# Rescheduling of the per-batch token transposes, value projections and key projections across PSUM banks in the attention loop

A Trainium2 kernel in raw Bass, reviewed for correctness before it was run.

## The reference

~~~python
import numpy as np
import jax
import jax.numpy as jnp
def _softmax(x, axis=-1):
    return jax.nn.softmax(x, axis=axis)
def _gelu(x):
    return jax.nn.gelu(x, approximate=True)
def _silu(x):
    return jax.nn.silu(x)
def _sigmoid(x):
    return jax.nn.sigmoid(x)
def _layernorm(x, axis=-1, eps=1e-05):
    m = jnp.mean(x, axis=axis, keepdims=True)
    v = jnp.var(x, axis=axis, keepdims=True)
    return (x - m) / jnp.sqrt(v + eps)
def _scatter_add(tgt, idx, src, axis=0):
    return tgt.at[idx].add(src)
def _segment_sum(src, seg, n):
    return jax.ops.segment_sum(src, seg, n)
kernel_name = 'mk_xattn_ffn_d1_seqx_r4_6f6e0c'
def setup_inputs(seed: int=0):
    np.random.seed(seed)
    _w = jnp.asarray
    def _rec_inputs():
        import jax
        import jax.numpy as jnp
        _rk = jax.random.key(seed)
        x = 7.22e-05 + 1 * jax.random.normal(jax.random.fold_in(_rk, 1), (8, 512, 512), jnp.float32)
        _lenS = 512 - jax.random.randint(jax.random.fold_in(_rk, 7), (8,), 0, max(1, 512 // 4) + 1, jnp.int32)
        _lenS2 = 1601 - jax.random.randint(jax.random.fold_in(_rk, 8), (8,), 0, max(1, 1601 // 4) + 1, jnp.int32)
        _ctx_512P = jax.random.normal(jax.random.fold_in(_rk, 11), (8, 16, 128), jnp.float32)
        _ctx_512c = jax.random.dirichlet(jax.random.fold_in(_rk, 511), 0.3 * jnp.ones((16,), jnp.float32), (8, 1601))
        _ctx_512t = jnp.einsum('bsk,bkd->bsd', _ctx_512c, _ctx_512P)
        _ctx_512t = _ctx_512t * jax.lax.rsqrt(jnp.mean(jnp.square(_ctx_512t)) + 1e-12) * 0.953939
        ctx_512 = -0.000514642 + 1.00011 * (_ctx_512t + 0.3 * jax.random.normal(jax.random.fold_in(_rk, 611), (8, 1601, 128), jnp.float32))
        return (x, ctx_512)
    x, ctx_512 = _rec_inputs()
    def _L0_xattn_setup():
        import jax, jax.numpy as jnp
        import numpy as np
        B, S, H, NH, L = (2, 512, 512, 16, 128)
        HD = H // NH
        key = jax.random.key(seed)
        k1, k2, k3, k4, k5 = jax.random.split(key, 5)
        scale = 0.02
        return {'q': jax.random.normal(k1, (B, S, H), dtype=jnp.float32), 'latent_kv': jax.random.normal(k2, (B, S, L), dtype=jnp.float32), 'Wq': jax.random.normal(k3, (H, H), dtype=jnp.float32) * scale, 'Wkv_expand': jax.random.normal(k4, (2 * H, L), dtype=jnp.float32) * scale, 'Wout': jax.random.normal(k5, (H, H), dtype=jnp.float32) * scale}
    _L0_xattn_all = _L0_xattn_setup()
    _L0_xattn_in = {k: v for k, v in _L0_xattn_all.items() if k in ('Wq', 'Wkv_expand', 'Wout')}
    del _L0_xattn_all
    def _L0_ffn_setup():
        import jax, jax.numpy as jnp
        import numpy as np
        TOP_K = 2
        key = jax.random.key(seed)
        k1, k2, k3, k4, k5 = jax.random.split(key, 5)
        B, S, H, O, E = (2, 256, 512, 512, 8)
        hidden_states = jax.random.normal(k1, (B, S, H), dtype=jnp.float32)
        router_w = jax.random.normal(k2, (O * E, H), dtype=jnp.float32) * 0.02
        router_b = jnp.zeros((O * E,), dtype=jnp.float32)
        expert_w = jax.random.normal(k3, (E, O, H), dtype=jnp.float32) * 0.02
        expert_b = jnp.zeros((E, O), dtype=jnp.float32)
        return {'hidden_states': hidden_states, 'router_w': router_w, 'router_b': router_b, 'expert_w': expert_w, 'expert_b': expert_b}
    _L0_ffn_all = _L0_ffn_setup()
    _L0_ffn_in = {k: v for k, v in _L0_ffn_all.items() if k in ('router_w', 'router_b', 'expert_w', 'expert_b')}
    del _L0_ffn_all
    return {'x': x, 'ctx_512': ctx_512, 'L0_xattn_Wq': _L0_xattn_in['Wq'], 'L0_xattn_Wkv_expand': _L0_xattn_in['Wkv_expand'], 'L0_xattn_Wout': _L0_xattn_in['Wout'], 'L0_ffn_router_w': _L0_ffn_in['router_w'], 'L0_ffn_router_b': _L0_ffn_in['router_b'], 'L0_ffn_expert_w': _L0_ffn_in['expert_w'], 'L0_ffn_expert_b': _L0_ffn_in['expert_b']}
def reference(x, ctx_512, L0_xattn_Wq, L0_xattn_Wkv_expand, L0_xattn_Wout, L0_ffn_router_w, L0_ffn_router_b, L0_ffn_expert_w, L0_ffn_expert_b):
    import jax
    import jax.numpy as jnp
    def _L0_xattn_ref(q, latent_kv, Wq, Wkv_expand, Wout):
        import jax, jax.numpy as jnp
        import numpy as np
        B, S, H, NH, L = (2, 512, 512, 16, 128)
        HD = H // NH
        b, sq, _ = q.shape
        sk = latent_kv.shape[1]
        qp = q @ Wq.T
        kv = latent_kv @ Wkv_expand.T
        k, v = jnp.split(kv, 2, axis=-1)
        qh = qp.reshape(b, sq, NH, HD).transpose(0, 2, 1, 3)
        kh = k.reshape(b, sk, NH, HD).transpose(0, 2, 1, 3)
        vh = v.reshape(b, sk, NH, HD).transpose(0, 2, 1, 3)
        inv_sqrt_d = 1.0 / jnp.sqrt(jnp.float32(HD))
        scores = jnp.einsum('bhqd,bhkd->bhqk', qh, kh) * inv_sqrt_d
        causal = jnp.tril(jnp.ones((sq, sk), dtype=bool))
        scores = jnp.where(causal, scores, jnp.finfo(scores.dtype).min)
        attn = jax.nn.softmax(scores, axis=-1)
        out = jnp.einsum('bhqk,bhkd->bhqd', attn, vh)
        out = out.transpose(0, 2, 1, 3).reshape(b, sq, H)
        return out @ Wout.T
    def _L0_ffn_ref(hidden_states, router_w, router_b, expert_w, expert_b):
        import jax, jax.numpy as jnp
        import numpy as np
        TOP_K = 2
        B, S, H = hidden_states.shape
        E, O, _ = expert_w.shape
        T = B * S
        h = hidden_states.reshape(T, H)
        logits = (h @ router_w.T + router_b).reshape(T, O, E)
        probs = jax.nn.softmax(logits.astype(jnp.float32), axis=-1)
        w, sel = jax.lax.top_k(probs, TOP_K)
        w = w / jnp.sum(w, axis=-1, keepdims=True)
        w = w.astype(h.dtype)
        t_idx = jnp.arange(T)[:, None, None]
        c = jnp.zeros((T, E), dtype=h.dtype).at[t_idx, sel].add(w)
        expert_out = jnp.einsum('th,eoh->teo', h, expert_w) + expert_b[None, :, :]
        final = jnp.einsum('te,teo->to', c, expert_out)
        return final.reshape(B, S, O)
    x = x + _L0_xattn_ref(_layernorm(x, axis=-1), ctx_512, L0_xattn_Wq, L0_xattn_Wkv_expand, L0_xattn_Wout)
    x = x + _L0_ffn_ref(_layernorm(x, axis=-1), L0_ffn_router_w, L0_ffn_router_b, L0_ffn_expert_w, L0_ffn_expert_b)
    return x
_drawn_inputs = setup_inputs
def setup_inputs(seed=0):
    import zlib
    import numpy as np
    out = dict(_drawn_inputs(seed))
    spreads = {'L0_ffn_router_b': (0.0, 0.1), 'L0_ffn_expert_b': (0.0, 0.1)}
    factors = {'L0_xattn_Wq': 22.881}
    for name, (base, spread) in spreads.items():
        noise = np.random.default_rng([zlib.crc32(name.encode()), seed]).standard_normal(out[name].shape)
        drawn = base * np.exp(spread * noise) if base else spread * noise
        out[name] = jnp.asarray(drawn.astype(out[name].dtype))
    for name, factor in factors.items():
        out[name] = (out[name] * factor).astype(out[name].dtype)
    return out
~~~

## The kernel before

This version passed the check below.

Parts that the change does not touch are left out, as marked.

~~~python
from contextlib import ExitStack
import concourse.bass as bass
from concourse import mybir
ALU = mybir.AluOpType
ACT = mybir.ActivationFunctionType
F32 = mybir.dt.float32
F32R = mybir.dt.float32r
BF16 = mybir.dt.bfloat16
AX_X = mybir.AxisListType.X
P = 128
B, S, H = 8, 512, 512
NH, HD = 16, 32
KC = H // P
QB = S // P
HC = P // HD
NE, O = 8, 512
ND = NE - 1
NT = B * S // P
NB = B * KC
UNITS = QB * 2
LEAD = 3
AHEAD = 3
STACK = 3 * HD
SHIFT_ROWS = 2
STACK_DMAS = 3 * HC // 2
SCALE = float(HD) ** -0.5
EPS = 1e-5
MASKED = -1e30
def build(nc, x, ctxT, wqT, wkvT, woT, routerT, router_b, expertT, expert_b, out):
    ctx = ExitStack()
    with ctx:
        def sem(name):
            return ctx.enter_context(nc.semaphore(name))
# ... lines 34 to 76 left out
        QH, QL, KH, KL = range(4)
# ... lines 78 to 119 left out
        EARLY = 3
# ... lines 121 to 151 left out
        x1 = nc.dram_tensor("x1", [NT * P, H], F32, kind="Internal").ap()
        lg_all = nc.dram_tensor("lg_all", [NT * P, ND * O], F32, kind="Internal").ap()
        w_fix = nc.dram_tensor("w_fix", [NE, H, O], F32, kind="Internal").ap()
        rows_neg = nc.dram_tensor("rows_neg", [NE, KC * O], F32, kind="Internal").ap()
        rows_less = nc.dram_tensor("rows_less", [ND, O], F32, kind="Internal").ap()
        rows_bias = nc.dram_tensor("rows_bias", [ND, O], F32, kind="Internal").ap()
        hT_all = nc.dram_tensor("hT_all", [NT * P, 2 * H], F32, kind="Internal").ap()
        pairs = [ctx.enter_context(nc.psum_tensor(f"pair{i}", [P, 2, 512], F32)) for i in range(2)]
        ps = [ctx.enter_context(nc.psum_tensor(f"ps{i}", [P, 512], F32)) for i in range(4, 8)]
# ... lines 161 to 190 left out
        COUNTS = NE
        SUMS = NE - 1
        FIRSTS = (NE - 1) * 3
        FIRST_GROUPS = ((1, 2), (3, 4), (5, 6), (7,))
        STEPS = 5
        PIECES = 6
        PER_ROUTE = 4
        PER_EXPERT = 3
        FIRST = 3
        FIRST_ORDER = [(0, 0), (0, 1), (1, 0), (1, 1), (0, 2), (1, 2)]
        FIRST_ORDER += [(k, i) for k in range(2, ND) for i in range(FIRST)]
        FIRST_POST = 4
        ROUTED = (NT - 1 - FIRST_POST) * PER_ROUTE
        FINISHING = NT * PIECES + PIECES
# ... lines 205 to 220 left out
            return ap.bitcast(F32)
        def three(pe, dst, lh, ll, rh, rl, start, stop):
            pe.matmul(dst, lh, rh, start=start, stop=False)
            pe.matmul(dst, lh, rl, start=False, stop=False)
            return pe.matmul(dst, ll, rh, start=False, stop=stop)
        def target(c, v):
            k = v + LEAD
            return 1 + k // UNITS, k % UNITS
        def masked(c, v, last):
            return v in (3, 4) or c == 0 and v > 4 and not last
        def out_bank(i, last):
            return i % 2 if last else 0
        def block_of(v):
            return QB - 1 - v // 2
        def both_heads(bank, w):
            return bank[:, 0:2 * w].rearrange("p (j w) -> p j w", j=2)
        def first_pass_of(v):
            return both_heads(s_ps[:, v % 2], P) if v >= UNITS - 2 else s_ps
        def second_pass_of(v):
            return both_heads(e_ps[:, v % 2], S - v // 2 * P) if v >= UNITS // 2 else e_ps
        TURN = 5
        LAST = 7
        QUERY = {0: 0, 2: 1, 3: 2, 4: 3}
        VALUE = {0: 0, 2: 1, 3: 2, 4: 3}
        SUMMED = 1
        STATISTICS = ((2, 0), (2, 1), (3, 0), (3, 1))
        NORMALISED = ((2, 7), (3, 1), (3, 3), (3, 7))
        WARMING = (16, 2, 3, 3)
        LAST_GROUP = {3: 0, 5: 1, 7: 2}
        TURNED = {6: (0, 1), 7: (2, 3)}
        OUT_BUF = (0, 1, 2, 0)
        def inverted_step(c, first):
            return 1 if c == 1 and not first else 2
        def refined_step(c, first):
            return inverted_step(c, first) + 1
        def scaled_step(c, first):
            return inverted_step(c, first) + 2
        SPLIT = {(3, 5): 0, (3, 6): 1, (0, 1): -2, (0, 6): -1}
        SPLIT_LAST = {(3, 0): 0, (3, 2): 1, (0, 1): -2, (0, 6): -1}
        ADDS = 2 * (QB - 1)
        def key_bank(c):
            return 0 if c == 0 else 1
        def key_step(c):
            return 5 if c == 0 else 6
        OUT_STEPS = (((1, 0), (1, 1), (1, 2), (1, 3)), ((1, 5), (1, 6), (1, 7), (2, 0)),
                     ((2, 2), (2, 3), (2, 4), (2, 5)), ((3, 0), (3, 2), (3, 3), (3, 5)))
        RESIDUALS = ((1, 4), (2, 1), (2, 7), (3, 7))
        OUT_FIRST_LAST = ((1, 0), (1, 4), (2, 0), (2, 4))
        def key_rest(c):
            return {0: (0, 5), 1: (1, 7), 2: (2, 7), 3: (3, 7)}[c]
        FIX_EXPERT = 1
        EXPERT_FIXES = 2 * NE
        FIXED = ((2, 0), (2, 1), (3, 0), (3, 1), (3, 2), (3, 3))
        FIXES = 5
        FIX_EARLY = {(3, 0): tuple((0, q) for q in range(FIXES)),
                     (3, 4): tuple((1, q) for q in range(FIXES - 1))}
        def out_block(c, v, last):
            if not last:
                for i, steps in enumerate(OUT_STEPS):
                    if (c, v) in steps:
# ... lines 281 to 286 left out
            return None
        def summed_block(c, v, last):
            if not last:
                return RESIDUALS.index((c, v)) if (c, v) in RESIDUALS else None
            step = c * UNITS + v
            at = out_block(step // UNITS, step % UNITS, last)
            return at[0] if at and at[1] == KC - 1 else None
        SLOTS = {"ln": QB, "ln2": 2}
        NORMED = {"ln": "xn_ok", "ln2": "hn_ok"}
# ... lines 296 to 302 left out
        PREPARED = 16 * (2 + KC)
        RAW_BASE = routerT[:, 0, :].rearrange("(c p) o -> p c o", p=P)
# ... lines 305 to 310 left out
        FIRST_STACKS = ("first", "second", "third")
        STACK_SP = ((0, 1), (0, 2), (0, 0), (2, 1), (2, 2), (2, 0))
        STACK_ACT = ((1, 2), (1, 0), (1, 1), (3, 2), (3, 0), (3, 1))
        FIRST_STEPS = (0, 2, 4, 6, 1, 3, 5, 7)
        STACK_SECOND = ((0, 0), (1, 1), (0, 2), (1, 0), (0, 1), (1, 2), (2, 0), (3, 1), (2, 2), (3, 0), (2, 1), (3, 2))
# ... lines 316 to 325 left out
        FIRST_X = ("x0_in", "x1_in", "x2_in", "x_in")
        KEYS, VALUES = slice(0, H), slice(H, 2 * H)
        CHUNK0, CHUNK1, CHUNKS = slice(0, P), slice(P, 2 * P), slice(2 * P, H)
        WQ_ROWS = wqT.rearrange("(c p) n -> p c n", p=P)
        block = ctx.enter_context(nc.Block())
        @block.sync
        def _(sp):
            for i in range(QB):
                sp.dma_start(xt[:, i, :], x[i * P:(i + 1) * P, :]).then_inc(s[FIRST_X[i]], 16)
            sp.dma_start(ctx_raw[:], ctxT[0:P, :]).then_inc(s["ctx_in"], 16)
            sp.dma_start(wq_raw[:, :, CHUNK0], WQ_ROWS[:, :, CHUNK0]).then_inc(s["wq0_in"], 16)
# ... lines 337 to 353 left out
            def load_x(b):
                sp.wait_ge(s["xT_mm"], b * QB)
                sp.dma_start(xt[:], tokens(x, b)).then_inc(s["x_in"], 16)
            def block(ap, b, i):
                return ap[b * S + i * P:b * S + (i + 1) * P, :]
# ... lines 359 to 526 left out
        def _(pe):
            def freed(task, k):
                for name in {"Q": ("q_hi", "q_lo"), "K": ("k_hi", "k_lo"), "V": ("v_ok",),
                             "LNT": ("xT_hi", "xT_lo"), "WO": ("x1_ok",)}[task]:
                    pe.wait_ge(s[name], k + 1)
            def norm_turn(g, i, bank):
                pe.wait_ge(s["xn_ok"], g + 1)
                for k in range(KC):
                    mm = pe.transpose(bank[:, k * P:(k + 1) * P], xt[:, i, k * P:(k + 1) * P], ident[:])
                mm.then_inc(s["xT_mm"], 1)
            def queries(n, c, k, bank=j_ps[1]):
                if c == 0 and k == 0:
                    pe.wait_ge(s["xT_hi"], n + QB)
                    pe.wait_ge(s["xT_lo"], n + QB)
                cols = slice(c * P, (c + 1) * P)
                mm = three(pe, bank[:], wq_h[:, k, cols], wq_l[:, k, cols], xnT_h[:, k, :], xnT_l[:, k, :],
                           k == 0, k == KC - 1)
                if k == KC - 1:
                    mm.then_inc(s["q_mm"], 1)
            def keys(c, b, bank):
                if c == 0:
                    pe.wait_ge(s["ctx_split"], (b + 1) * 2)
                cols = slice(c * P, (c + 1) * P)
                three(pe, bank[:], wkv_h[:, cols], wkv_l[:, cols], ctx_h[:], ctx_l[:], True, True)\
                    .then_inc(s["k_mm"], 1)
            def values(kb, bank=j_ps[0]):
                rows = slice(kb * P, (kb + 1) * P)
                three(pe, bank[:], ctx_h[:, rows], ctx_l[:, rows], wkv_h[:, H:2 * H], wkv_l[:, H:2 * H],
                      True, True)\
                    .then_inc(s["v_mm"], 1)
            def project_out(b, i, c, bank):
                rows = slice(i * P, (i + 1) * P)
                mm = three(pe, j_ps[bank][:], oT_h[:, c, rows], oT_l[:, c, rows], wo_h[:, c, :], wo_l[:, c, :],
                           c == 0, c == KC - 1)
                if c == KC - 1:
# ... lines 562 to 589 left out
            def turn_maxima(n, c):
                pe.wait_ge(s["negmax"], (n + 1) * UNITS * 2)
                if some(n - 1):
                    pe.wait_ge(s["refined"], 2 * (n - 1))
                pe.transpose(r_ps, nmax[:, c % 2, :], ident[:]).then_inc(s["turned"], 1)
            def shifted_scores(n, c, v, final=False):
                u = n * UNITS + v
# ... lines 597 to 618 left out
            def values_of(n, c, b, kb):
                pe.wait_ge(s["causal"], n * UNITS + 2 * kb + 2)
                pe.wait_ge(s["v_ok"], b * QB + kb + 1)
                if kb == 0:
                    if some(n):
                        pe.wait_ge(s["o_ok"], n)
                for hh in range(HC):
                    h = c * HC + hh
# ... lines 627 to 631 left out
            def first_sums(n, turned):
                if turned:
                    pe.wait_ge(s["nm_hi"], n + 2)
                    pe.wait_ge(s["nm_lo"], n + 2)
                for hh in range(HC):
                    mm = pe.matmul(d_ps[hh * HD:(hh + 1) * HD, 0:P], ones[:], pT[0][:, hh, 0:P],
# ... lines 638 to 695 left out
            for half in range(2):
                pe.wait_ge(s["xT_hi"], 2 * half + 2)
                pe.wait_ge(s["xT_lo"], 2 * half + 2)
                part = slice(half * 2 * P, (half + 1) * 2 * P)
                for k in range(KC):
# ... lines 701 to 741 left out
            for v in range(LEAD):
                scores(1, 1, v, (0, 1) if v < LEAD - 1 else (0,))
                if v < LEAD - 1:
                    warm((6, 3)[v], o_ps[:, 0:P])
            pe.wait_ge(s["st_ones"], KC)
            def body(b, first, more, further):
                last = not more
                held = [("K", b * KC + AHEAD - 1), ("Q", b * KC + AHEAD - 1)]
                def take(bank, task, k):
                    freed(*held[bank])
                    held[bank] = (task, k)
                for c in range(KC):
                    n = b * KC + c
                    ahead = more or c == 0
                    def project(v):
                        i, chunk = out_block(c, v, last)
                        if i == 0:
                            pe.wait_ge(s["o_hi"], (b - 1) * KC + chunk + 1)
                            pe.wait_ge(s["o_lo"], (b - 1) * KC + chunk + 1)
                        if chunk == 0:
                            take(out_bank(i, last), "WO", (b - 1) * QB + i)
                        project_out(b - 1, i, chunk, out_bank(i, last))
                    def turn_tokens(i):
                        take(1 - i % 2, "LNT", (b + 1) * QB + i)
                        norm_turn((b + 1) * QB + i, i, j_ps[1 - i % 2])
                    if first and c == 1:
                        pe.wait_ge(s["wo_hi"], 2)
                        pe.wait_ge(s["wo_lo"], 1)
                    for v in range(UNITS):
                        out = not first and out_block(c, v, last) is not None
                        final = last and c == KC - 1
                        shifted_scores(n, c, v, final)
                        g, vv = target(c, v - 1)
                        if not masked((c if v else c - 1) % KC, (v - 1) % UNITS, last) and (more or c + g < KC):
                            scores(n + g, (c + g) % KC, vv, (1,))
                        if c == 0 and v in VALUE and not first:
                            take(0, "V", b * QB + VALUE[v])
                            values(VALUE[v])
                        if v in QUERY and ahead:
                            if QUERY[v] == 0:
                                take(1, "Q", n + AHEAD)
                            queries(n + AHEAD, (c + AHEAD) % KC, QUERY[v])
                        if v == SUMMED and not (first and c == 0):
                            finish_group(n - 1, (c - 1) % KC, b if c else b - 1)
                        if final and v in LAST_GROUP:
                            last_group(LAST_GROUP[v])
                        if v == key_step(c) and ahead:
                            take(key_bank(c), "K", n + AHEAD)
                            keys((c + AHEAD) % KC, b if c == 0 else b + 1, j_ps[key_bank(c)])
                        if c == 0 and more:
                            for i in TURNED.get(v, ()):
                                turn_tokens(i)
                        if v == LAST and not final:
                            values_of(n, c, b, 0)
                            first_sums(n, more or c < KC - 1)
                            values_of(n, c, b, 1)
                        if out:
                            project(v)
                        g, vv = target(c, v)
                        if more or c + g < KC:
                            if masked(c, v, last):
                                scores(n + g, (c + g) % KC, vv, mask=True)
                            else:
                                scores(n + g, (c + g) % KC, vv, (0,))
                        if v == TURN and (more or c < KC - 1):
                            turn_maxima(n + 1, c + 1)
            def epilogue():
                last_group(QB - 1)
                pe.wait_ge(s["exps"], NB * UNITS)
                for i in range(QB):
                    for c in range(KC - 1):
                        project_last(i, c)
                turn_block(0, 0)
                for i in range(QB):
                    project_last(i, KC - 1)
# ... lines 817 to 836 left out
            def first_three():
                for n, (k, i) in enumerate(FIRST_ORDER):
# ... lines 839 to 844 left out
                    if n < 2:
                        pe.wait_ge(s["refined"], 2 * (NB - 1 + n))
                    elif n < 2 + QB:
                        pe.wait_ge(s["x1_ok"], (B - 1) * QB + n - 1)
# ... lines 849 to 903 left out
        def _(act):
# ... lines 905 to 910 left out
            def hi_router(k):
# ... lines 912 to 914 left out
                act.wait_ge(s["fw_fix"], (k + 1) * FIXES)
                act.activation(w_h[:, k], w_raw[:, k], ACT.Copy).then_inc(s["fw_hi"], 1)
            def hi_weight(dst, src, loaded, done):
                act.wait_ge(s[loaded], 16)
                act.activation(dst, src, ACT.Copy).then_inc(s[done], 1)
            def turned_tokens(g, i, bank):
                act.wait_ge(s["xT_mm"], g + 1)
                act.activation(xnT_h[:, :, i * P:(i + 1) * P], bank[:].rearrange("p (k q) -> p k q", k=KC), ACT.Copy)\
                    .then_inc(s["xT_hi"], 1)
            def hi_of(n, part, name, bank):
                act.wait_ge(s[name + "_mm"], n + 1)
                if not isinstance(n, int) or n >= 3:
                    stacked = 0 if isinstance(n, int) and n == 3 else n - 1
                    wait_stacked(act, stacked, 0)
                    wait_stacked(act, stacked, 1)
                act.activation(heads_of(n)[:, part], bank[:], ACT.Copy, scale=SCALE if name == "q" else 1.0)\
                    .then_inc(s[name + "_hi"], 1)
            def hi_shift(n):
                act.wait_ge(s["turned"], n + 1)
                if some(n * (16 * SHIFT_ROWS)):
                    act.wait_ge(s["rows_in"], n * (16 * SHIFT_ROWS))
                act.activation(nm_h[0:HC * QB, :], r_ps, ACT.Copy).then_inc(s["nm_hi"], 1)
            def hi_outputs(n, c, b):
                act.wait_ge(s["o_ok"], n + 1)
                if c == 0 and some(b * QB):
                    act.wait_ge(s["wo_mm"], b * QB)
                act.activation(oT_h[:, c, :], o_sb[OUT_BUF[c]][:], ACT.Copy).then_inc(s["o_hi"], 1)
            def inverse(n, c, totals=d_ps):
                act.wait_ge(s["summed"], n + 1)
                before = n - (0, 3, 3, 2)[c]
# ... lines 945 to 951 left out
            def norm_tokens(g, i):
                act.wait_ge(s["ln_nb"], g + 1 - QB)
                act.activation(xt[:, i, :], xt[:, i, :], ACT.Identity, scale=rstd[:, i:i + 1], bias=nmean[:, i:i + 1])\
                    .then_inc(s["xn_ok"], 1)
            act.preload_act_table_set("natural_log_exp_and_others")
            def shift_ones(k):
# ... lines 958 to 977 left out
            def first_values(kb, bank):
                act.wait_ge(s["v_mm"], kb + 1)
                act.activation(v_sb[:, kb, :], bank[:], ACT.Copy).then_inc(s["v_ok"], 1)
            turned_tokens(0, 0, first_x_ps[0])
            act.wait_ge(s["ctx_in"], 16)
            act.activation(ctx_h[:], ctx_raw[:], ACT.Copy).then_inc(s["ctx_split"], 1)
            hi_weight(wkv_h[:, KEYS], wkv_raw[:, KEYS], "wk_in", "wk_hi")
            turned_tokens(1, 1, first_x_ps[1])
# ... lines 986 to 1009 left out
            act.wait_ge(s["prep_in"], 5 * 16)
            act.activation(neg_expert[0:NE, :], neg_expert[0:NE, :], ACT.Copy, scale=-1.0).then_inc(s["prep_ok"], 1)
            for name in ("wk_lo", "wq0_lo", "wq1_lo", "wq_lo", "wv_lo"):
                act.wait_ge(s[name], 1)
            def body(b, first, more, further):
                last = not more
                for c in range(KC):
                    n = b * KC + c
                    ahead = more or c == 0
                    for v in range(UNITS):
                        u = n * UNITS + v
                        kb, pair = v // 2, 2 * (v % 2)
                        if first and c == 0 and v == 2:
                            act.wait_ge(s["wo_lo"], 1)
                        src = (s_ps if v % 2 else e_ps) if last and c == KC - 1 else second_pass_of(v)
                        act.wait_ge(s["shifted"], u + 1)
                        if some(n):
                            act.wait_ge(s["pv"], (n - 1) * QB + kb + 1)
                            act.wait_ge(s["added"], (n - 1) * ADDS + max(v - 1, v % 2 + 1))
                        act.activation(pT[kb][:, pair:pair + 2, :], src[:, :, 0:S - kb * P], ACT.Exp, bias=zero[:])\
                            .then_inc(s["exps"], 1)
                        if c == 0 and v in VALUE and not first:
                            kv = VALUE[v]
                            act.wait_ge(s["v_mm"], b * QB + kv + 1)
                            if some(b):
                                act.wait_ge(s["pv"], (b * KC - 1) * QB + kv + 1)
                            act.activation(v_sb[:, kv, :], j_ps[0][:], ACT.Copy).then_inc(s["v_ok"], 1)
                        if QUERY.get(v) == KC - 1 and ahead:
                            hi_of(n + AHEAD, QH, "q", j_ps[1])
                        if c == 0 and more:
                            for i in TURNED.get(v, ()):
                                turned_tokens((b + 1) * QB + i, i, j_ps[1 - i % 2])
                        if v == key_step(c) and ahead:
                            hi_of(n + AHEAD, KH, "k", j_ps[key_bank(c)])
                        if v == TURN and (more or c < KC - 1):
                            hi_shift(n + 1)
                        split = SPLIT_LAST if last else SPLIT
                        if (c, v) in split and not (first and c == 0):
                            d = split[c, v]
                            if first:
                                act.wait_ge(s["prep_out"], PREPARED)
                            hi_outputs(n - c + d, d % KC, b if d >= 0 else b - 1)
                        if v == inverted_step(c, first) and not (first and c == 0):
                            if first and c == 2:
                                act.wait_ge(s["prep_out"], PREPARED)
                            inverse(n - 1, (c - 1) % KC)
                        if last and (c, v) in FIXED:
                            load_router(FIXED.index((c, v)))
                        if (c, v) in NORMALISED and further:
# ... lines 1059 to 1068 left out
            def hi_block(t, i):
                act.wait_ge(s["hT_mm"], t + 1)
                if t >= FIRST:
                    act.wait_ge(s["lg_mm"], FIRST_ORDER.index((ND - 1, 1)) + 1 if t == FIRST else (t - 1) * ND)
                    act.wait_ge(s[f"hT_out{t % 2}"], t // 2 * 16)
                act.activation(hT_h[i], h_ps[:].rearrange("p (k q) -> p k q", k=KC), ACT.Copy).then_inc(s["hT_hi"], 1)
            over_batches(act, body, epilogue)
            def firsts(t, group):
# ... lines 1077 to 1120 left out
            def hi_expert(e):
                act.wait_ge(s[f"raw{e}_in"], 16)
                if e == ND:
                    act.wait_ge(s["lg_out_d"], 2 * 16)
                act.activation(w_h[:, e], w_raw[:, e], ACT.Copy).then_inc(s["ew_hi"], 1)
            def normed(t, i):
                act.wait_ge(s["ln2_nb"], t - 1)
# ... lines 1128 to 1130 left out
            def copy_logits(t, k):
# ... lines 1132 to 1138 left out
                else:
# ... lines 1140 to 1149 left out
                    dst = (ev_a[:, 0, :], ev_a[:, 1, :], ev_a[:, 2, :], ev_d[:, 0, :], ev_d[:, 1, :], ev_c[:],
                           ev_a[:, 0, :])[k]
                act.activation(dst, l_ps[k % 4], ACT.Copy).then_inc(s["lg_ok"], 1)
                if t == NT - 1 and k == 2:
                    act.wait_ge(s["lg_ok"], t * ND + 3)
                    act.dma_start(logits_of(t, 0, 3), ev_a[:]).then_inc(s["lg_out_a"], 16)
            def copy_first(n, k, i):
                act.wait_ge(s["lg_mm"], n + 1)
                if k in (3, 6):
                    act.wait_ge(s[f"lg_first{i}"], k // 3 * 16)
                act.activation(ev_first[i][:, k % 3, :], first_bank(n), ACT.Copy).then_inc(s["lg_ok"], 1)
            HI_LATE = {3: 2, 6: 3, 9: 4, 12: 5, 15: 6}
            def first_three():
# ... lines 1163 to 1234 left out
        def _(dve):
# ... lines 1236 to 1243 left out
            def normed(g, slot, src, dst, name, ok):
                dve.wait_ge(s[name + "_rs"], (g + 1) * 2)
                dve.tensor_scalar(dst, src, moments[:, slot, 0:1], rstd[:, slot:slot + 1], ALU.subtract, ALU.mult)\
                    .then_inc(s[ok], 1)
            def block_statistics(b, i):
                if b == 0:
                    dve.wait_ge(s[FIRST_X[i]], 16)
                elif i == 0:
                    dve.wait_ge(s["x_in"], (b + 1) * 16)
                statistics(b * QB + i, i, xt[:, i, :], "ln")
                mean_variance(b * QB + i, i, "ln")
            def norm_block(i):
                normed(i, i, xt[:, i, :], xt[:, i, :], "ln", "xn_ok")
            def turned_tokens(g, i, bank):
                dve.wait_ge(s["xT_hi"], g + 1)
                cols = slice(i * P, (i + 1) * P)
                dve.tensor_tensor(xnT_l[:, :, cols], bank[:].rearrange("p (k q) -> p k q", k=KC),
                                  f32(xnT_h[:, :, cols]), ALU.subtract).then_inc(s["xT_lo"], 1)
            def lo_of(n, part, name, bank):
                dve.wait_ge(s[name + "_hi"], n + 1)
                full, heads = bank, heads_of(n)
                hi = f32(heads[:, part - 1])
                if name == "q":
                    dve.scalar_tensor_tensor(heads[:, part], full[:], SCALE, hi, ALU.mult, ALU.subtract)\
                        .then_inc(s["q_lo"], 1)
                else:
                    dve.tensor_tensor(heads[:, part], full[:], hi, ALU.subtract).then_inc(s["k_lo"], 1)
            def maxima(n, c, v, mask=False):
                u = n * UNITS + v
# ... lines 1273 to 1286 left out
            def lo_shift(n):
                dve.wait_ge(s["nm_hi"], n + 1)
                if some(n * (16 * SHIFT_ROWS)):
                    dve.wait_ge(s["rows_in"], n * (16 * SHIFT_ROWS))
                rows = slice(0, HC * QB)
                dve.tensor_tensor(nm_l[rows, :], r_ps, f32(nm_h[rows, :]), ALU.subtract).then_inc(s["nm_lo"], 1)
            def refined(n, c, totals=d_ps):
                dve.wait_ge(s["recips"], n + 1)
                o = o_sb[OUT_BUF[c]]
                dve.scalar_tensor_tensor(totals[:], totals[:], -1.0, o[:], ALU.mult, ALU.mult).then_inc(s["refined"], 1)
                dve.wait_ge(s["refined"], 2 * n + 1)
                dve.scalar_tensor_tensor(o[:], totals[:], 2.0, o[:], ALU.add, ALU.mult).then_inc(s["refined"], 1)
            def scaled(n, c, totals=o_ps):
                dve.wait_ge(s["refined"], (n + 1) * 2)
                o = o_sb[OUT_BUF[c]]
                dve.tensor_tensor(o[:], totals[:], o[:], ALU.mult).then_inc(s["o_ok"], 1)
            def residual(b, i, bank):
                dve.wait_ge(s[f"xr_in{i % 2}"], (b * (QB // 2) + i // 2 + 1) * 16)
                dve.wait_ge(s["wo_mm"], b * QB + i + 1)
                dve.tensor_tensor(xr[:, i % 2, :], j_ps[bank][:], xr[:, i % 2, :], ALU.add).then_inc(s["x1_ok"], 1)
            def residual_last(i):
                if i < 2:
# ... lines 1309 to 1346 left out
            def body(b, first, more, further):
                last = not more
                for c in range(KC):
                    n = b * KC + c
                    ahead = more or c == 0
                    for v in range(UNITS):
                        if v == TURN + 1 and (more or c < KC - 1):
                            lo_shift(n + 1)
                        if not (first and c == 0):
                            if v == refined_step(c, first):
                                refined(n - 1, (c - 1) % KC)
                            if v == scaled_step(c, first):
                                scaled(n - 1, (c - 1) % KC)
                        i = None if first else summed_block(c, v, last)
                        if i is not None:
                            residual(b - 1, i, out_bank(i, last))
                        if (c, v) == key_rest(c) and more:
                            lo_of(n + AHEAD, KL, "k", j_ps[key_bank(c)])
                        if c == 0 and more:
                            for i in TURNED.get(v, ()):
                                turned_tokens((b + 1) * QB + i, i, j_ps[1 - i % 2])
                        if (c, v) in STATISTICS and further:
                            block_statistics(b + 2, STATISTICS.index((c, v)))
                        g, vv = target(c, v)
                        if more or c + g < KC:
                            maxima(n + g, (c + g) % KC, vv, masked(c, v, last))
                        if (c, v) == key_rest(c) and last and c == 0:
                            lo_of(n + AHEAD, KL, "k", j_ps[key_bank(c)])
                        if QUERY.get(v) == KC - 1 and ahead:
                            lo_of(n + AHEAD, QL, "q", j_ps[1])
                        if last:
                            for k, q in FIX_EARLY.get((c, v), ()):
                                fix_router(k, q)
            def epilogue():
                refined(NB - 1, KC - 1, last_d_ps)
                scaled(NB - 1, KC - 1, last_o_ps)
                stats2(0, 0)
# ... lines 1384 to 1399 left out
            def fix_router(k, q):
# ... lines 1401 to 1410 left out
                if q < 2:
                    dve.tensor_tensor(w, w, base[:, half], ALU.subtract).then_inc(s["fw_fix"], 1)
                elif q < 4:
                    dve.wait_ge(s["fw_fix"], k * FIXES + q - 1)
# ... lines 1415 to 1437 left out
            def lo_block(t, i):
                dve.wait_ge(s["hT_hi"], t + 1)
                dve.tensor_tensor(hT_l[i], h_ps[:].rearrange("p (k q) -> p k q", k=KC), f32(hT_h[i]),
                                  ALU.subtract).then_inc(s["hT_lo"], 1)
            def stats2(t, i):
                dve.wait_ge(s[f"xb_in{i}"], (t // 2 + 1) * 16)
# ... lines 1444 to 1446 left out
            def lo_router(e):
                dve.wait_ge(s["fw_hi"], e + 1)
                dve.tensor_tensor(w_l[:, e], w_raw[:, e], f32(w_h[:, e]), ALU.subtract).then_inc(s["fw_lo"], 1)
            for b in range(B):
                body(b, b == 0, b < B - 1, b < B - 2)
            epilogue()
            def best_two(t, piece):
# ... lines 1454 to 1468 left out
                else:
# ... lines 1470 to 1478 left out
                    dve.wait_ge(s["second_ok"], t + 1)
                    dve.tensor_tensor(gap, tree[:, 8], second[:], ALU.subtract).then_inc(s["gap_ok"], 1)
                    if t:
                        dve.wait_ge(s["c_sum"], t * SUMS)
# ... lines 1483 to 1523 left out
            WEIGHED = {3: (0, 1, 2), 4: (3, 4, 5), 5: (6, 7)}
# ... lines 1525 to 1553 left out
            def lo_expert(e):
                dve.wait_ge(s["ew_hi"], e + 1)
                dve.tensor_tensor(w_l[:, e], w_raw[:, e], f32(w_h[:, e]), ALU.subtract).then_inc(s["ew_lo"], 1)
            def expert(t, e):
                i = t % 2
# ... lines 1559 to 1577 left out
        def _(pool):
            pool.memset(ident[:], 0.0).then_inc(s["const_z"], 1)
            pool.memset(future[:], 0.0).then_inc(s["const_z"], 1)
            pool.memset(minus_half[:], -0.5).then_inc(s["const_z"], 1)
# ... lines 1582 to 1593 left out
            pool.wait_ge(s["const_mask"], 1)
            pool.tensor_tensor(ident_r[:], ident[:], zero[:].broadcast_to([P, P]), ALU.add).then_inc(s["const_r"], 1)
            pool.tensor_tensor(mask_r[:], diagonal, zero[:].broadcast_to([P, P]), ALU.add).then_inc(s["const_r"], 1)
            def lo_context(b):
                pool.wait_ge(s["ctx_split"], b * 2 + 1)
                pool.tensor_tensor(ctx_l[:], ctx_raw[:], f32(ctx_h[:]), ALU.subtract).then_inc(s["ctx_split"], 1)
            def split_context(b):
                pool.wait_ge(s["ctx_in"], (b + 1) * 16)
# ... lines 1602 to 1627 left out
            def lo_weight(made, dst, src, hi, done):
                pool.wait_ge(s[made], 1)
                pool.tensor_tensor(dst, src, f32(hi), ALU.subtract).then_inc(s[done], 1)
            for i in range(QB):
                deviation(i, i, "ln")
            pool.wait_ge(s["xn_ok"], QB)
            lo_context(0)
            lo_weight("wk_hi", wkv_l[:, KEYS], wkv_raw[:, KEYS], wkv_h[:, KEYS], "wk_lo")
# ... lines 1636 to 1671 left out
            pool.wait_ge(s["wo_hi"], 2)
            pool.tensor_tensor(wo_l[:], wo_raw[:], f32(wo_h[:]), ALU.subtract).then_inc(s["wo_lo"], 1)
            pool.wait_ge(s["wo_lo"], 1)
            pool.wait_ge(s["prep_in"], 5 * 16)
# ... lines 1676 to 1678 left out
            pool.tensor_tensor(bias_row[router_rows, :], bias_row[router_rows, :], bias_base[router_rows, :],
                               ALU.subtract).then_inc(s["prep_ok"], 1)
            def whole(w):
                return w.rearrange("(p a) o -> p (a o)", p=P)
# ... lines 1683 to 1697 left out
            def body(b, first, more, further):
                for c in range(KC):
                    n = b * KC + c
                    for v in range(UNITS):
                        if n < NB - 1:
                            hide_future(n * UNITS + v, v // 2, v)
                        if v >= 2 and n < NB - 1:
                            pool.wait_ge(s["causal"], n * UNITS + v + 1)
                            add(n, v)
                        if v == 0 and c == 1 and more:
                            split_context(b + 1)
                        split = SPLIT if more else SPLIT_LAST
                        if (c, v) in split and not (first and c == 0):
                            d = split[c, v]
                            lo_outputs(n - c + d, d % KC)
                        if (c, v) in STATISTICS and further:
                            scales(b + 2, STATISTICS.index((c, v)))
            def epilogue():
                lo_outputs(NB - 2, KC - 2)
                deviation(0, 0, "ln2")
                lo_outputs(NB - 1, KC - 1)
            for b in range(B):
# ... lines 1720 to 1745 left out
_OUT = "out_0_dram"
def kernel(x, ctx_512, L0_xattn_Wq, L0_xattn_Wkv_expand, L0_xattn_Wout, L0_ffn_router_w, L0_ffn_router_b,
# ... lines 1748 to 1764 left out
    args = [nc.dram_tensor(n, a.shape, mybir.dt.from_np(a.dtype), kind="ExternalInput").ap()
            for n, a in arrays.items()]
    out = nc.dram_tensor(_OUT, (B * S, H), F32, kind="ExternalOutput").ap()
# ... lines 1768 to 1771 left out
~~~

## The change

The change replaces the late, token-wise transposes of the next batch's normalised input with feature-wise transposes spread over steps 2, 4, 5 and 6 of each batch's first group. They borrow `j_ps[0]`, `d_ps` and `o_ps` while those banks are idle, so the next group's query projection can start as soon as feature chunk k is split. Key projections all move to step 6 in bank 1, and value projections move to steps 0, 3, 4 and 5, behind the query matmuls. The last chunk of the previous batch's output split moves to (1, 0). With the late burst gone, the extra PE masking of scores in group 0 is dropped.

~~~diff
--- before.py
+++ after.py
@@ -226,9 +226,9 @@
         def target(c, v):
             k = v + LEAD
             return 1 + k // UNITS, k % UNITS
         def masked(c, v, last):
-            return v in (3, 4) or c == 0 and v > 4 and not last
+            return v in (3, 4)
         def out_bank(i, last):
             return i % 2 if last else 0
         def block_of(v):
             return QB - 1 - v // 2
@@ -240,35 +240,38 @@
             return both_heads(e_ps[:, v % 2], S - v // 2 * P) if v >= UNITS // 2 else e_ps
         TURN = 5
         LAST = 7
         QUERY = {0: 0, 2: 1, 3: 2, 4: 3}
-        VALUE = {0: 0, 2: 1, 3: 2, 4: 3}
+        VALUE = {0: 0, 3: 1, 4: 2, 5: 3}
         SUMMED = 1
         STATISTICS = ((2, 0), (2, 1), (3, 0), (3, 1))
         NORMALISED = ((2, 7), (3, 1), (3, 3), (3, 7))
         WARMING = (16, 2, 3, 3)
         LAST_GROUP = {3: 0, 5: 1, 7: 2}
-        TURNED = {6: (0, 1), 7: (2, 3)}
+        TURNED = {2: 0, 4: 1, 5: 2, 6: 3}
+        TURNED_HI = {2: 0, 4: 1, 5: 2, 6: 3}
+        TURNED_LO = {2: 0, 4: 1, 6: 2, 7: 3}
+        TURNED_PS = (j_ps[0], d_ps, o_ps, j_ps[0])
         OUT_BUF = (0, 1, 2, 0)
         def inverted_step(c, first):
             return 1 if c == 1 and not first else 2
         def refined_step(c, first):
             return inverted_step(c, first) + 1
         def scaled_step(c, first):
             return inverted_step(c, first) + 2
-        SPLIT = {(3, 5): 0, (3, 6): 1, (0, 1): -2, (0, 6): -1}
+        SPLIT = {(3, 5): 0, (3, 6): 1, (0, 1): -2, (1, 0): -1}
         SPLIT_LAST = {(3, 0): 0, (3, 2): 1, (0, 1): -2, (0, 6): -1}
         ADDS = 2 * (QB - 1)
         def key_bank(c):
-            return 0 if c == 0 else 1
+            return 1
         def key_step(c):
-            return 5 if c == 0 else 6
+            return 6
         OUT_STEPS = (((1, 0), (1, 1), (1, 2), (1, 3)), ((1, 5), (1, 6), (1, 7), (2, 0)),
                      ((2, 2), (2, 3), (2, 4), (2, 5)), ((3, 0), (3, 2), (3, 3), (3, 5)))
         RESIDUALS = ((1, 4), (2, 1), (2, 7), (3, 7))
         OUT_FIRST_LAST = ((1, 0), (1, 4), (2, 0), (2, 4))
         def key_rest(c):
-            return {0: (0, 5), 1: (1, 7), 2: (2, 7), 3: (3, 7)}[c]
+            return {0: (0, 7), 1: (1, 7), 2: (2, 7), 3: (3, 7)}[c]
         FIX_EXPERT = 1
         EXPERT_FIXES = 2 * NE
         FIXED = ((2, 0), (2, 1), (3, 0), (3, 1), (3, 2), (3, 3))
         FIXES = 5
@@ -533,12 +536,18 @@
                 pe.wait_ge(s["xn_ok"], g + 1)
                 for k in range(KC):
                     mm = pe.transpose(bank[:, k * P:(k + 1) * P], xt[:, i, k * P:(k + 1) * P], ident[:])
                 mm.then_inc(s["xT_mm"], 1)
+            def turn_features(g, k):
+                if k == 0:
+                    pe.wait_ge(s["xn_ok"], g + QB)
+                for i in range(QB):
+                    mm = pe.transpose(TURNED_PS[k][:, i * P:(i + 1) * P], xt[:, i, k * P:(k + 1) * P], ident[:])
+                mm.then_inc(s["xT_mm"], 1)
             def queries(n, c, k, bank=j_ps[1]):
-                if c == 0 and k == 0:
-                    pe.wait_ge(s["xT_hi"], n + QB)
-                    pe.wait_ge(s["xT_lo"], n + QB)
+                if c == 0:
+                    pe.wait_ge(s["xT_hi"], n + k + 1)
+                    pe.wait_ge(s["xT_lo"], n + k + 1)
                 cols = slice(c * P, (c + 1) * P)
                 mm = three(pe, bank[:], wq_h[:, k, cols], wq_l[:, k, cols], xnT_h[:, k, :], xnT_l[:, k, :],
                            k == 0, k == KC - 1)
                 if k == KC - 1:
@@ -760,11 +769,22 @@
                             pe.wait_ge(s["o_lo"], (b - 1) * KC + chunk + 1)
                         if chunk == 0:
                             take(out_bank(i, last), "WO", (b - 1) * QB + i)
                         project_out(b - 1, i, chunk, out_bank(i, last))
-                    def turn_tokens(i):
-                        take(1 - i % 2, "LNT", (b + 1) * QB + i)
-                        norm_turn((b + 1) * QB + i, i, j_ps[1 - i % 2])
+                    def turn_block_of(k):
+                        g = (b + 1) * QB + k
+                        if k in (0, KC - 1):
+                            take(0, "LNT", g)
+                        elif k == 1:
+                            pe.wait_ge(s["nm_hi"], n + 1)
+                            pe.wait_ge(s["nm_lo"], n + 1)
+                            if not first:
+                                pe.wait_ge(s["refined"], 2 * n)
+                        elif not first:
+                            pe.wait_ge(s["o_ok"], n)
+                        turn_features(g, k)
+                    def turned_done(k):
+                        freed("LNT", (b + 1) * QB + k)
                     if first and c == 1:
                         pe.wait_ge(s["wo_hi"], 2)
                         pe.wait_ge(s["wo_lo"], 1)
                     for v in range(UNITS):
@@ -773,26 +793,27 @@
                         shifted_scores(n, c, v, final)
                         g, vv = target(c, v - 1)
                         if not masked((c if v else c - 1) % KC, (v - 1) % UNITS, last) and (more or c + g < KC):
                             scores(n + g, (c + g) % KC, vv, (1,))
-                        if c == 0 and v in VALUE and not first:
-                            take(0, "V", b * QB + VALUE[v])
-                            values(VALUE[v])
                         if v in QUERY and ahead:
                             if QUERY[v] == 0:
                                 take(1, "Q", n + AHEAD)
                             queries(n + AHEAD, (c + AHEAD) % KC, QUERY[v])
+                        if c == 0 and v in VALUE and not first:
+                            take(0, "V", b * QB + VALUE[v])
+                            values(VALUE[v])
                         if v == SUMMED and not (first and c == 0):
                             finish_group(n - 1, (c - 1) % KC, b if c else b - 1)
                         if final and v in LAST_GROUP:
                             last_group(LAST_GROUP[v])
                         if v == key_step(c) and ahead:
                             take(key_bank(c), "K", n + AHEAD)
                             keys((c + AHEAD) % KC, b if c == 0 else b + 1, j_ps[key_bank(c)])
-                        if c == 0 and more:
-                            for i in TURNED.get(v, ()):
-                                turn_tokens(i)
+                        if c == 0 and more and v in TURNED:
+                            turn_block_of(TURNED[v])
                         if v == LAST and not final:
+                            if c == 0 and more:
+                                turned_done(2)
                             values_of(n, c, b, 0)
                             first_sums(n, more or c < KC - 1)
                             values_of(n, c, b, 1)
                         if out:
@@ -803,8 +824,10 @@
                                 scores(n + g, (c + g) % KC, vv, mask=True)
                             else:
                                 scores(n + g, (c + g) % KC, vv, (0,))
                         if v == TURN and (more or c < KC - 1):
+                            if c == 0 and more:
+                                turned_done(1)
                             turn_maxima(n + 1, c + 1)
             def epilogue():
                 last_group(QB - 1)
                 pe.wait_ge(s["exps"], NB * UNITS)
@@ -920,8 +943,11 @@
             def turned_tokens(g, i, bank):
                 act.wait_ge(s["xT_mm"], g + 1)
                 act.activation(xnT_h[:, :, i * P:(i + 1) * P], bank[:].rearrange("p (k q) -> p k q", k=KC), ACT.Copy)\
                     .then_inc(s["xT_hi"], 1)
+            def hi_features(g, k):
+                act.wait_ge(s["xT_mm"], g + 1)
+                act.activation(xnT_h[:, k, :], TURNED_PS[k][:], ACT.Copy).then_inc(s["xT_hi"], 1)
             def hi_of(n, part, name, bank):
                 act.wait_ge(s[name + "_mm"], n + 1)
                 if not isinstance(n, int) or n >= 3:
                     stacked = 0 if isinstance(n, int) and n == 3 else n - 1
@@ -1035,17 +1061,16 @@
                                 act.wait_ge(s["pv"], (b * KC - 1) * QB + kv + 1)
                             act.activation(v_sb[:, kv, :], j_ps[0][:], ACT.Copy).then_inc(s["v_ok"], 1)
                         if QUERY.get(v) == KC - 1 and ahead:
                             hi_of(n + AHEAD, QH, "q", j_ps[1])
-                        if c == 0 and more:
-                            for i in TURNED.get(v, ()):
-                                turned_tokens((b + 1) * QB + i, i, j_ps[1 - i % 2])
                         if v == key_step(c) and ahead:
                             hi_of(n + AHEAD, KH, "k", j_ps[key_bank(c)])
                         if v == TURN and (more or c < KC - 1):
                             hi_shift(n + 1)
+                        if c == 0 and more and v in TURNED_HI:
+                            hi_features((b + 1) * QB + TURNED_HI[v], TURNED_HI[v])
                         split = SPLIT_LAST if last else SPLIT
-                        if (c, v) in split and not (first and c == 0):
+                        if (c, v) in split and not (first and c < 2):
                             d = split[c, v]
                             if first:
                                 act.wait_ge(s["prep_out"], PREPARED)
                             hi_outputs(n - c + d, d % KC, b if d >= 0 else b - 1)
@@ -1258,8 +1283,11 @@
                 dve.wait_ge(s["xT_hi"], g + 1)
                 cols = slice(i * P, (i + 1) * P)
                 dve.tensor_tensor(xnT_l[:, :, cols], bank[:].rearrange("p (k q) -> p k q", k=KC),
                                   f32(xnT_h[:, :, cols]), ALU.subtract).then_inc(s["xT_lo"], 1)
+            def lo_features(g, k):
+                dve.wait_ge(s["xT_hi"], g + 1)
+                dve.tensor_tensor(xnT_l[:, k, :], TURNED_PS[k][:], f32(xnT_h[:, k, :]), ALU.subtract).then_inc(s["xT_lo"], 1)
             def lo_of(n, part, name, bank):
                 dve.wait_ge(s[name + "_hi"], n + 1)
                 full, heads = bank, heads_of(n)
                 hi = f32(heads[:, part - 1])
@@ -1361,11 +1389,10 @@
                         if i is not None:
                             residual(b - 1, i, out_bank(i, last))
                         if (c, v) == key_rest(c) and more:
                             lo_of(n + AHEAD, KL, "k", j_ps[key_bank(c)])
-                        if c == 0 and more:
-                            for i in TURNED.get(v, ()):
-                                turned_tokens((b + 1) * QB + i, i, j_ps[1 - i % 2])
+                        if c == 0 and more and v in TURNED_LO:
+                            lo_features((b + 1) * QB + TURNED_LO[v], TURNED_LO[v])
                         if (c, v) in STATISTICS and further:
                             block_statistics(b + 2, STATISTICS.index((c, v)))
                         g, vv = target(c, v)
                         if more or c + g < KC:
@@ -1706,9 +1733,9 @@
                             add(n, v)
                         if v == 0 and c == 1 and more:
                             split_context(b + 1)
                         split = SPLIT if more else SPLIT_LAST
-                        if (c, v) in split and not (first and c == 0):
+                        if (c, v) in split and not (first and c < 2):
                             d = split[c, v]
                             lo_outputs(n - c + d, d % KC)
                         if (c, v) in STATISTICS and further:
                             scales(b + 2, STATISTICS.index((c, v)))
~~~

## The check

The check is the build for the chip, then a run in the instruction-level simulator with its race detector on. The run must end, and the outputs must be finite and agree with the reference within bounds. The ways it can end:

A. it passes
B. a data race: two accesses to the same memory (SBUF, PSUM or DRAM) that nothing orders, a PSUM bank conflict among them
C. a semaphore race: a wait that different increments can meet, or an increment or clear that is not ordered with a wait and can change what the wait sees
D. deadlock or hang: instructions wait on each other for ever, whether the build finds the cycle, the simulator stops, or the run times out
E. NaN or inf turns up in an output or on the way
F. wrong values: finite, but they differ from the reference by more than the check allows
G. a read of memory that was never written or still holds another tile's data, or an access out of bounds
H. the build refuses the kernel: no space, an operand or instruction that the hardware rules do not allow, or a check of the builder such as low-precision accumulation
I. the chip stops the program with an error

## The review, before the run

**Checked and found safe**

- **`xnT_h`/`xnT_l` overwritten while group 4b+3 still reads them.** Queries for k = 0..3 run on PE at steps 0, 2, 3, 4. The matching transposes follow at 2, 4, 5, 6, and `hi_features` waits `xT_mm >= g + 1`. `lo_features` follows through `xT_hi`.
- **`xT_*` counts.** There are four increments per batch, as before. `queries` with c == 0 waits `n + k + 1`, which is 4(b+1)+k+1 and matches feature k. The visible prologue handles its first queries by halves with its own waits (2, then 4).
- **`d_ps`.** `turn_block_of(1)` waits `nm_hi`/`nm_lo >= n + 1` and `refined >= 2 * n`. `turned_done(1)` runs before `turn_maxima` writes `r_ps`, which appears to share that bank.
- **`o_ps`.** Feature 2 waits `o_ok >= n` and `turned_done(2)` precedes `values_of`. The first batch should be covered by earlier `exps` and `negmax` waits.
- **Bank 0 inside a batch.** The sequence V0, LNT0, V1, V2, V3, LNT3, WO is tracked exactly by `take`.
- **Deadlock at c = 0.** PE step 3 needs `xT_lo` of feature 0, which DVE gives at step 2. PE step 4 needs `refined`, given at DVE step 3 after ACT's `inverse` at step 2. PE step 5 needs DVE step 4. PE step 7 needs `lo_features(2)` at DVE step 6. No cycle found.
- **Output split.** At (1, 0), `n - c + d` is 4b+1-1-1 = 4b-1, the same group as before. PE needs it only at (1, 3), and ACT's next `inverse` comes at (1, 1). `first and c < 2` skips it where no previous batch exists.
- **Masking.** PE and DVE both take it from `masked`. The half-scores at (0, 5..7) and (1, 0) stay paired.

**Least trusted place: bank 1 at the start of each batch after the first**

`body` begins with `held = [("K", b * KC + AHEAD - 1), ("Q", b * KC + AHEAD - 1)]`. This does not describe what the previous batch left behind. At c = 3 of batch b-1, PE does `take(1, "Q", 4b+2)` and then, at step 6, `take(1, "K", 4b+2)`, since `key_bank(3)` is 1. The last occupant of `j_ps[1]` is therefore K(4b+2). ACT reads it at (3, 6), and DVE reads it in `lo_of` at `key_rest(3)` = (3, 7).

In the old order, step 0 ran `take(0, "V", ...)` first. That waited `k_hi` and `k_lo >= 4b+3`, so it also protected bank 1 by accident. The new order runs the query block first. `take(1, "Q", n + AHEAD)` waits only `q_hi`/`q_lo >= 4b+3`, and `q_lo` was produced at DVE step (3, 4). `queries(n + 3, 3, 0)` has c == 3, so it adds no wait, and it writes `j_ps[1]` with start=True. The `k_lo` wait comes only afterwards, with the values.

Other visible waits between the key matmul and this write do not reach DVE (3, 7):

- `nm_lo` is DVE (3, 6).
- `o_ok` is DVE (3, 4).
- A `negmax` wait for the half-scores should reach only the previous unit, at DVE (3, 6).
- An `exps` wait would cover ACT's read but not DVE's.

For b = 1 the pair is DVE's read for K(6) against PE's write for Q(7), in the same bank and all quadrants. The Trainium skill's PSUM page says such an overlap between two engines is a collision, so this is a hazard as well as a stale-data risk. Only a hidden wait, such as the shift-row DMA being issued after a `k_lo` wait on SP, could close it. The natural order issues those rows first.

**Numerics.** The arithmetic is the same, and the transposes move the same values.

Chances: A 0.15, B 0.72, C 0.02, D 0.05, E 0.01, F 0.03, G 0.01, H 0.01, I 0.00.

Forecast: B

## The result

The version failed with a data race.

~~~text
PsumBankConflict: PSUM bank conflict (core 0): PE WRITE(ps7) and the earlier DVE READ(ps7) both use PSUM bank 7, partitions 0-31, and nothing orders them: the earlier instruction is DVE instruction #197 and engine PE is only synchronized with DVE instructions through #196. Two engines may not access one 2048-byte PSUM bank within the same 32-partition quadrant at the same time, reads included and whether or not their bytes overlap (here partitions 0-127 on DVE and 0-127 on PE): the bank is one single-ported RAM per partition and the hardware does not arbitrate. On trn2 the NEFF runs to completion and NRT reports TRAINIUM_NC_ERROR_TYPE_PSUM_COLLISION (NRT_EXEC_COMPLETED_WITH_ERR, code 1004), a colliding read can return corrupted data and a colliding Activation or DVE write is mostly dropped; measured for every pairing of a PE write, an Activation read or write and a DVE read or write in one block, clean across quadrants and across banks. Order the two with a semaphore wait, or put them on different banks. (neuron-cc's scheduler fences such pairs, in a pass concourse does not run; Tile serializes the accesses to each PSUM bank.)
Prior Instruction I-9892 : DVE TensorTensor wait:S[k_hi]>=7 out=[dt.float32r@qk_73_set+1536:[[2048, 128], [1, 512]]] in=[dt.float32@ps7_set:[[512, 128], [1, 512]], dt.float32@qk_73_set+1024:[[2048, 128], [1, 512]]] op=AluOpType.subtract  update:S[k_lo]++1
Current Instruction I-2139 :  PE Matmult wait:S[q_lo]>=R[PE_tmp_2135] out=[dt.float32@ps7_set:[[512, 128], [1, 512]]] in=[dt.float32r@xnT_h_67_set:[[2048, 128], [1, 512]], dt.float32r@wq_h_62_set+384:[[2048, 128], [1, 128]]] start_tensor_calc=True stop_tensor_calc=False tile_size=(128, 128) tile_position=(0, 0) 
~~~

## The repair

A later version passed the same check. Against the failing version:

~~~diff
--- before.py
+++ after.py
@@ -749,19 +749,19 @@
             warm(4, o_ps[:, 0:P])
             turn_maxima(0, 0)
             for v in range(LEAD):
                 scores(1, 1, v, (0, 1) if v < LEAD - 1 else (0,))
                 if v < LEAD - 1:
                     warm((6, 3)[v], o_ps[:, 0:P])
             pe.wait_ge(s["st_ones"], KC)
             def body(b, first, more, further):
                 last = not more
-                held = [("K", b * KC + AHEAD - 1), ("Q", b * KC + AHEAD - 1)]
+                held = [("K", b * KC + AHEAD - 1), ("Q" if first else "K", b * KC + AHEAD - 1)]
                 def take(bank, task, k):
                     freed(*held[bank])
                     held[bank] = (task, k)
                 for c in range(KC):
                     n = b * KC + c
                     ahead = more or c == 0
                     def project(v):
                         i, chunk = out_block(c, v, last)
                         if i == 0:
~~~

## Why

**The two instructions.** The prior instruction is a DVE subtract that waits `S[k_hi]>=7`, reads `ps7` and increments `k_lo`. In `lo_of`, `dve.wait_ge(s[name + "_hi"], n + 1)` makes this the low half of K(6). It is called as `lo_of(n + AHEAD, KL, "k", ...)` at `key_rest(3)` = (3, 7). With `AHEAD = 3` that is n = 3, so batch 0, group 3.

The current instruction is a PE matmul with `start_tensor_calc=True`. It reads `wq_h` at +384 and `xnT_h` at +0. Column offset 384 is chunk 3 and k is 0, so it is the first matmul of `queries(n + AHEAD, 3, 0)`, issued at step (0, 0) of a batch. After K(6), the next one in the code is Q(7) in batch 1. Both instructions name `ps7`, so `ps7` is `j_ps[1]`, whose definition is left out.

**Why nothing orders them.** At c = 3 of batch 0, PE does `take(1, "Q", 6)` at step 0 and `take(key_bank(c), "K", n + AHEAD)`, which is `take(1, "K", 6)`, at step 6. K(6) is thus the last occupant of bank 1. Batch 1 then builds a new list:

`held = [("K", b * KC + AHEAD - 1), ("Q", b * KC + AHEAD - 1)]`

This says that bank 1 holds Q(6). So `take(1, "Q", 7)` waits `q_hi` and `q_lo` to 7, and never `k_lo`. The printed matmul does carry a `q_lo` wait. Q(6)'s low half was made at DVE step (3, 4), well before (3, 7). `queries` adds no wait, because its `xT` waits are only for c == 0.

Other waits bring PE up to DVE instruction #196, and the read is #197. In batch 0 the DVE code places nothing between the `maxima` call of (3, 6) and `lo_of` at (3, 7). This fits PE having followed DVE as far as that call, one instruction short. Which wait does it is in lines left out.

**Why the version before passed.** The list was just as wrong there, since `key_bank(3)` was already 1. But the value block stood before the query block. `take(0, "V", ...)` called `freed("K", 4b+2)` first and so waited `k_lo >= 4b+3` by way of bank 0's entry. The change moved the value block below the query block, so that wait now comes after the write. The hazard repeats at the start of every batch from b = 1; the report shows one case.

**The repair.** It changes one line: the second entry becomes `("Q" if first else "K", b * KC + AHEAD - 1)`. For b = 1, `take(1, "Q", 7)` now waits `k_hi` and `k_lo >= 7`. The increment that brings `k_lo` to 7 is the one attached to the prior instruction. This is a real order between read and write, not a silenced check. The first batch keeps "Q", which fits a prologue that is partly left out.

The repair leaves bank 0's entry at `("K", ...)`. From batch 2 on, bank 0's last occupant is an output projection, yet the entry still covers it. DVE runs `residual` before `lo_of` inside step (3, 7), so `k_lo` comes after both.

**Not settled.** The register's value in the PE wait is not printed, so batch 1 is counted from `k_hi>=7` and the +384 offset. Whether the data would have come out wrong in this run is not shown. Moving the query block back below the value block should also restore the order; not run.

## On a chip

Yes, if the two overlap in time, or if the write comes before the read. The Trainium skill's PSUM page says that a PE write and a VectorE read in one bank and quadrant at once raise a collision, ending with status 1004, and that the read mostly returns wrong data; here that would spoil the low half of a key block. Whether the two would actually overlap on a chip depends on timing and was not run.

## The review in hindsight

The review named the cause and the letter. The deciding step was to compare the initial `held` list with what the previous batch last put in each bank: "The last occupant of `j_ps[1]` is therefore K(4b+2)." It then saw that the old value block had "also protected bank 1 by accident". It named the pair, DVE's read for K(6) against PE's write for Q(7), and judged that the visible waits reach only DVE (3, 6). The tool's #196 against #197 agrees.

One gap is real. The review closed bank 0 only "inside a batch" with "tracked exactly by `take`". From b = 1, bank 0's first entry is not its last occupant either. At b = 1 that occupant is feature 3's transposes, whose `lo_features` read at (0, 7) comes before `lo_of` at (3, 7). From b = 2 the entry is safe because `residual` at (3, 7) precedes `lo_of` in the DVE loop. These lines were visible and went unchecked.

## What to carry to other kernels

When a helper records who last used each PSUM bank, check its starting state at the loop boundary against what the previous trip really left in every bank, not only the updates inside the trip. When two blocks on one engine change places, list every semaphore wait the first one made and ask which later writes relied on it. A wait made for one bank may have been the only thing ordering another.
